# A change to a kernel

A Trainium2 kernel in raw Bass. Each change is traced through the code before it is run; then its result is given, and at the end why.

## The inputs

From the reference program:

~~~python
kernel_name = 'mk_vit_tower_d2_tok_img256_r4_6ba091'
~~~

The reference program's inputs, by name, type and shape:

~~~text
x: float32 [64, 3, 224, 224]
L0_tok_W: float32 [64, 768]
L0_tok_b: float32 [64]
L0_attn_Wq: float32 [512, 64]
L0_attn_Wk: float32 [64, 64]
L0_attn_Wv: float32 [64, 64]
L0_attn_Wo: float32 [64, 512]
L0_ffn_Wg: float32 [8, 64]
L0_ffn_bg: float32 [8]
L0_ffn_W1: float32 [8, 256, 64]
L0_ffn_b1: float32 [8, 256]
L0_ffn_W2: float32 [8, 64, 256]
L0_ffn_b2: float32 [8, 64]
L1_attn_ln1_g: float32 [64]
L1_attn_ln1_b: float32 [64]
L1_attn_Wx: float32 [64, 256]
L1_attn_bx: float32 [256]
L1_attn_Wq: float32 [32, 4]
L1_attn_Wk: float32 [32, 4]
L1_attn_Wv: float32 [32, 32]
L1_attn_Wo: float32 [256, 64]
L1_attn_bo: float32 [64]
L1_attn_ln2_g: float32 [64]
L1_attn_ln2_b: float32 [64]
L1_attn_W1: float32 [64, 256]
L1_attn_b1: float32 [256]
L1_attn_W2: float32 [256, 64]
L1_attn_b2: float32 [64]
L1_ffn_attention_mask: float32 [8, 1, 1, 1024]
L1_ffn_wr: float32 [64, 1]
L1_ffn_br: float32 [1]
L1_ffn_w1: float32 [64, 256]
L1_ffn_b1: float32 [256]
L1_ffn_w2: float32 [256, 64]
L1_ffn_b2: float32 [64]
~~~

## The kernel

This version passes the check below. Parts that the changes do not touch are left out, as marked.

~~~python
from contextlib import ExitStack
import numpy as np
import concourse.bass as bass
from concourse import mybir
F32 = mybir.dt.float32
F32R = mybir.dt.float32r
ALU = mybir.AluOpType
ACT = mybir.ActivationFunctionType
AX_X = mybir.AxisListType.X
C = 64
PATCH = 16
SIDE = 14
TOK = SIDE * SIDE
CH = TOK // 2
G = 4
PAIR = 2 * TOK
IMG_ROW = 64
HALF_PX = PATCH // 2
QUADS = 8
HEADS = 8
EXPERTS = 8
EP = EXPERTS // 2
HCH = 2 * EXPERTS
LH, LR, LD = 8, 4, 32
# ... lines 25 to 28 left out
LN = {"a": 3, "m": 4, "3": 3, "4": 3, "5": 3, "6": 3}
# ... lines 30 to 35 stand in the diff
    if isinstance(value, int) and value <= 0:
        return
    eng.wait_ge(sem, value)
def wait_apart(eng, waits, sem, value):
    at_least(eng, sem, value)
    if not isinstance(value, int):
        eng.sem_inc(waits, 1)
class Links:
    def __init__(self, eng, sem, j, n):
        self.eng, self.sem, self.base, self.n, self.k = eng, sem, j * n, n, 0
    def mark(self, ins):
        self.k += 1
        ins.then_inc(self.sem, 1)
    def wait(self):
        self.eng.wait_ge(self.sem, self.base + self.k)
    def link(self, ins):
        self.mark(ins)
# ... lines 53 to 60 stand in the diff
    NP = B // 2
    with ExitStack() as ctx:
# ... lines 63 to 66 left out
        bank = [ctx.enter_context(nc.psum_tensor(f"bank{i}", [128, 512], F32)) for i in range(8)]
        v_dram = nc.dram_tensor("v_scratch", (NP, 2, C, TOK), F32, kind="Internal").ap()
        ctx_dram = nc.dram_tensor("ctx_scratch", (NP, 2, TOK, HEADS * C), F32, kind="Internal").ap()
        ident = sb("ident", [128, 128])
# ... lines 71 to 76 left out
        half = sb("half", [CH, G])
# ... lines 78 to 82 left out
        w1_hi = sb("w1_hi", [128, HCH, 128], F32R)
        w1_lo = sb("w1_lo", [128, HCH, 128], F32R)
        w2_t = sb("w2_t", [128, EP, 2, 128])
        wqk_hi, wqk_lo = sb("wqk_hi", [128, 64], F32R), sb("wqk_lo", [128, 64], F32R)
        wxa = sb("wxa", [128, 2, C + 1])
        wx_dup = sb("wx_dup", [128, 2, 2 * C])
        bdq, bdk = sb("bdq", [128, 2, 32]), sb("bdk", [128, 2, 32])
        bdv = sb("bdv", [128, 128])
        vt = sb("vt", [128, 2, C + 1])
        u_w = sb("u_w", [C + 1, LH, C])
        q_bias = sb("q_bias", [CH, 32])
        k_bias = sb("k_bias", [32, 1])
        m1_hi, m1_lo = sb("m1_hi", [128, 256], F32R), sb("m1_lo", [128, 256], F32R)
        f1_hi, f1_lo = sb("f1_hi", [128, 256], F32R), sb("f1_lo", [128, 256], F32R)
        m1_bias = sb("m1_bias", [128, 2])
        wr_hi, wr_lo = sb("wr_hi", [128, CH], F32R), sb("wr_lo", [128, CH], F32R)
        m2_w, f2_w = sb("m2_w", [128, 2, C]), sb("f2_w", [128, 2, C])
        tok_b = sb("tok_b", [128, 1])
        g1_dup, g2_dup = sb("g1_dup", [128, 1]), sb("g2_dup", [128, 1])
        g1_aug = sb("g1_aug", [C + 1, 1])
        ln1b, ln2b = sb("ln1b", [C, 1]), sb("ln2b", [C, 1])
        bx_c = sb("bx_c", [128, 2])
        mb1_c, fb1_c = sb("mb1_c", [128, 2]), sb("fb1_c", [128, 2])
# ... lines 106 to 108 left out
        bo_b, mb2_b, fb2_b = sb("bo_b", [CH, C]), sb("mb2_b", [CH, C]), sb("fb2_b", [CH, C])
        br_b = sb("br_b", [CH, 1])
        wk_dup = sb("wk_dup", [C, 128])
        wv_n, wg_n = sb("wv_n", [C, 2 * C]), sb("wg_n", [EXPERTS, 2 * C])
        wx_n = sb("wx_n", [C, 256])
        wo1_n = sb("wo1_n", [128, 2, C])
        q1_n, k1_n, v1_n = sb("q1_n", [128, LR]), sb("k1_n", [128, LR]), sb("v1_n", [128, LD])
        m1_n, f1_n = sb("m1_n", [128, 256]), sb("f1_n", [128, 256])
        wr_n = sb("wr_n", [128, 1])
        h = sb("h", [CH, NP, G, C])
        x_sb = sb("x_sb", [128, SIDE, SIDE * PATCH])
# ... lines 120 to 136 left out
        prob_t = [sb(f"prob_t{c}", [128, 2 * HEADS * CH]) for c in range(2)]
        ctx_sb = [sb(f"ctx_sb{c}", [CH, HEADS * C]) for c in range(2)]
# ... lines 139 to 146 stand in the diff
        gs = sb("gs", [CH, G, EXPERTS])
# ... lines 148 to 157 left out
        x_m, x_l1, x_l2, x_l3 = (x_parts[:, k * PAIR:(k + 1) * PAIR] for k in range(4))
        turned = prob_t[0][0:CH, 0:3 * G * 2 * C].rearrange("p (k g d c) -> p k g d c", k=3, g=G, d=2)
        y_m, y_2, x4 = (turned[:, k] for k in range(3))
        tie_w = prob_t[1][0:CH, 0:G * TOK].rearrange("p (g t) -> p g t", g=G)
        w_b = prob_t[1][0:CH, G * TOK:G * TOK + PAIR]
        base3 = prob_t[1][0:CH, G * TOK + PAIR:G * TOK + PAIR + G * C].rearrange("p (g c) -> p g c", g=G)
        fx, h4, o_t, o_sb = (ctx_sb[k // 2][:, :].rearrange("p (k g c) -> p k g c", k=2, g=G)[:, k % 2] for k in range(4))
        hid2, hid3 = (ctx_r[0][m][:, :, :].rearrange("p (k m) t -> p k (m t)", k=2) for m in range(2))
# ... lines 166 to 179 left out
        w_i = sb("w_i", [CH, G])
        rank_w = sb("rank_w", [CH, G])
        w_sel = sb("w_sel", [CH, G])
        S = {}
# ... lines 184 to 190 stand in the diff
             "v_written v_ld0 v_ld1 g_ready g_kept scores_ready max_ready exp_done pt_ready pt_dve pt_act "
             "pv_ready pv_kept back_ready ctx_norm ctx_wr0 ctx_wr1 ctx_ld00 ctx_ld01 ctx_ld10 ctx_ld11 wo_ready wo_sum wo_turned wo_added recip_done")
        sems("sp_waits pe_waits dve_waits")
        sems("xm_t xm_hi xm_split gate_ready gate_link gate_exp comb_ready comb_stored cb_ready cb_stored ff1_ready "
# ... lines 195 to 197 left out
        sems("l2_xt l2_hi l2_split l2_ff l2_gelu l2_out l2_h4 l2_base")
        sems("l3_xt l3_hi l3_split l3_w l3_wb l3_wi l3_wis l3_rank l3_ff l3_gelu l3_out l3_t l3_mul l3_fin l3_base "
             "l3_stored")
        v_ld = (S["v_ld0"], S["v_ld1"])
        x_ld = (S["x_ld0"], S["x_ld1"])
# ... lines 203 to 209 stand in the diff
        def g_cols(g):
            c, m = g // 2, g % 2
            return slice(m * TOK + c * CH, m * TOK + (c + 1) * CH)
# ... lines 213 to 217 left out
        def free_slot(eng, kind, j, k):
            s = slot_of(kind, j, k) - 2
            while s >= -len(SLOTS):
                n, what = s // len(SLOTS), SLOTS[s % len(SLOTS)]
                before = n + (what[0] == "g")
                if 0 <= before < NP:
                    if what[0] == "g":
                        eng.wait_ge(S["g_kept"], 4 * before + 2 * int(what[1]) + 2)
                    else:
# ... lines 227 to 249 stand in the diff
                L.append((f1_n[k * C:(k + 1) * C, :], a["L1_ffn_w1"]))
                L.append((wr_n[k * C:(k + 1) * C, :], a["L1_ffn_wr"]))
# ... lines 252 to 269 left out
            L.append((fb1_c[:, :], a["L1_ffn_b1"].rearrange("(k p) -> p k", k=2)))
            L.append((f2_w[:, :, :], a["L1_ffn_w2"].rearrange("(k p) o -> p k o", k=2)))
# ... lines 272 to 292 stand in the diff
                sp.dma_start(ctx_dram[j, m, c * CH:(c + 1) * CH, :], ctx_sb[c][:, :]).then_inc(ctx_wr[c], 16)
            def read_ctx(j, m):
                for c in range(2):
                    wait_apart(sp, S["sp_waits"], ctx_wr[c], 16 * (2 * j + m + 1))
                at_least(sp, S["wo_ready"], j - 1)
                src = ctx_dram[j, m].rearrange("s n -> (s n)").rearrange("(k p t) -> p k t", k=4, t=TOK)
# ... lines 299 to 302 left out
            def read_v(j, m):
                wait_apart(sp, S["sp_waits"], S["v_written"], 16 * (j + 1))
                wait_apart(sp, S["sp_waits"], S["pv_ready"], 4 * j - 2 + 2 * m)
                src = v_dram[j, m].rearrange("o s -> (o s)").rearrange("(k p d) -> p k d", k=2, d=C)
                sp.dma_start(v_tok[:, m, :, :], src).then_inc(v_ld[m], 16)
            def body1(i, live):
                def at(lag, step, *args):
                    if live(lag):
                        step(i - lag, *args)
                at(4, write_ctx, 3)
                at(3, write_ctx, 0)
                at(3, read_v, 1)
# ... lines 315 to 323 stand in the diff
            for j in range(0, NP):
                sp.wait_ge(S["l3_fin"], j + 1)
                for c in range(2):
                    dst = out.rearrange("(j m) (c p) d -> j c p m d", m=2, c=2)[j, c]
                    sp.dma_start(dst, o_sb[:, 2 * c:2 * c + 2, :]).then_inc(S["l3_stored"], 16)
            sp.wait_ge(S["l3_stored"], 32 * NP)
        @block.gpsimd
        def _(pool):
# ... lines 332 to 355 left out
            def norm_apply(j, n):
                tt = nc.gpsimd.tensor_tensor
                scale = rstd[n][:, :].unsqueeze(2).to_broadcast([CH, G, C])
                pool.wait_ge(S[f"pow_{n}"], POW[n] * j + 2)
                if n == "3":
                    at_least(pool, S["l1_x3b"], j)
                    at_least(pool, S["ln_4"], LN["4"] * j)
                    dst = x3
                else:
                    at_least(pool, S["ln_m"], LN["m"] * j)
                    dst = centred
                tt(dst[:, :, :], h[:, j], mv[n][:, :, 0:1].to_broadcast([CH, G, C]),
                   ALU.subtract).then_inc(S[f"pow_{n}"], 1)
                pool.wait_ge(S[f"pow_{n}"], POW[n] * j + 3)
                if n == "3":
                    tt(x3[:, :, :], x3[:, :, :], scale, ALU.mult).then_inc(S["ln_3"], 1)
# ... lines 372 to 377 stand in the diff
                pool.wait_ge(S["l3_base"], j + 1)
                at_least(pool, S["l3_stored"], 32 * j)
                nc.gpsimd.tensor_tensor(o_sb[:, :, :], o_t[:, :, :], base3[:, :, :], ALU.add).then_inc(S["l3_fin"], 1)
            pool.wait_ge(S["consts_ready"], 14)
            def spread_x(j, k):
                m, half = k // 2, k % 2
                pool.wait_ge(x_ld[m], 48 * (j + 1))
                if k == 0:
# ... lines 386 to 393 stand in the diff
                def at(lag, step, *args):
                    if live(lag):
                        step(i - lag, *args)
                at(1, rstd_pow, "a")
                at(0, spread_x, 0)
# ... lines 399 to 405 stand in the diff
                if ep > 1:
                    pool.wait_ge(S["prod_sum"], 3 * j + ep - 1)
                nc.gpsimd.tensor_tensor(prod[:, 0, :], prod[:, 0, :], prod[:, ep, :],
                                        ALU.add).then_inc(S["prod_sum"], 1)
# ... lines 410 to 434 left out
                def at(lag, step, *args):
                    if live(lag):
                        step(i - lag, *args)
# ... lines 438 to 454 left out
        def _(pe):
            pe.wait_ge(S["w_first"], 16 * N_FIRST)
            pe.wait_ge(S["consts_ready"], 14)
            def begin(name, *needs):
                at_least(pe, S["setup_done"], idx[name] - 7)
                for n in needs:
                    pe.wait_ge(S["setup_done"], idx[n] + 1)
            def done(ins):
                ins.then_inc(S["setup_mm"], 1)
            def mm(o, l, r, start=True, stop=True):
                return nc.tensor.matmul(o, l, r, start=start, stop=stop)
            def flat(t):
                return t[:, :, :, :].rearrange("p g k c -> p g (k c)")
# ... lines 468 to 481 left out
            begin("wo")
            for k in range(4):
# ... lines 484 to 544 stand in the diff
            def tok_part(j, q0, q1):
                if q0 == 0:
                    pe.wait_ge(S["x_spread"], 4 * (j + 1))
# ... lines 548 to 561 left out
            def turn_norm(y, o, ln, j, ready):
                pe.wait_ge(S[ln], LN[ln[3:]] * (j + 1))
                for g in range(G):
                    last = nc.tensor.transpose(o[:, g_cols(g)], y[:, g, 0:2 * C], ident[0:CH, 0:CH])
                last.then_inc(S[ready], 1)
# ... lines 567 to 641 left out
            def body1(i, live):
                def at(lag, step, *args):
                    if live(lag):
                        step(i - lag, *args)
# ... lines 646 to 687 left out
                at(2, weigh_v, 1)
# ... lines 689 to 695 stand in the diff
                    o = bank[4][0:CH, PAIR + g * EXPERTS:PAIR + (g + 1) * EXPERTS]
                    mm(o, x_m[:, g_cols(g)], wg_hi[:, :], start=True, stop=False)
# ... lines 698 to 704 left out
            def spread_gate(j, ep):
                if ep == 0:
                    pe.wait_ge(S["comb_stored"], j + 1)
                else:
                    pe.wait_ge(S["cb_stored"], EP * j + ep)
                mm(bank[4][:, 0:PAIR], pick_r[:, ep, :], comb_t[:, :]).then_inc(S["cb_ready"], 1)
            def ff1(j, u):
                for q in (2 * u, 2 * u + 1):
# ... lines 713 to 719 stand in the diff
                    at_least(pe, S["moe_added"], j)
                at_least(pe, S["prod_done"], EP * j + ep - 1)
# ... lines 722 to 778 left out
            def mlp_in(j, k, b, start, ready, gelu, hi, lo, x):
                if k == 0:
                    pe.wait_ge(S[start], j + 1)
                else:
                    pe.wait_ge(S[gelu], 2 * j + 1)
                mm2(bank[b][:, 0:PAIR], hi[:, k * 128:(k + 1) * 128], lo[:, k * 128:(k + 1) * 128],
                    x[:, :]).then_inc(S[ready], 1)
            def mlp_out(j, b, gelu, hid_t, w, ready):
                pe.wait_ge(S[gelu], 2 * j + 2)
                for g in range(G):
                    for k in range(2):
                        last = mm(bank[b][0:CH, g * C:(g + 1) * C], hid_t[:, k, g_cols(g)], w[:, k, :],
                                  start=(k == 0), stop=(k == 1))
# ... lines 792 to 802 stand in the diff
                turn_norm(flat(y_m), bank[4], "ln_m", j, "xm_t")
# ... lines 804 to 806 left out
            def turn_l2(j):
                at_least(pe, S["l2_h4"], j)
# ... lines 809 to 815 stand in the diff
            def l2_in(j, k):
                mlp_in(j, k, 6, "l2_split", "l2_ff", "l2_gelu", m1_hi, m1_lo, x_l2)
# ... lines 818 to 826 stand in the diff
                        step(i - lag, *args)
# ... lines 828 to 831 left out
# ... lines 832 to 837 stand in the diff
# ... lines 838 to 840 left out
# ... lines 841 to 849 stand in the diff
# ... lines 850 to 862 left out
# ... lines 863 to 877 stand in the diff
                nc.scalar.activation(dst[:, :], bank[b][:, 0:PAIR], ACT.Copy).then_inc(S[hi], 1)
# ... lines 879 to 916 left out
            def body1(i, live):
                def at(lag, step, *args):
                    if live(lag):
                        step(i - lag, *args)
                at(3, exps, 1, 2)
                at(3, exps, 1, 3)
                at(3, exps, 2, 0)
                at(3, store_probs, 1, 1)
                at(3, exps, 2, 1)
                at(2, store_xt)
                at(3, exps, 2, 2)
                at(3, exps, 2, 3)
                at(3, store_probs, 1, 3)
                at(2, store_g, 0)
                at(2, store_g, 1)
                at(3, store_probs, 2, 1)
                at(3, exps, 3, 0)
                at(3, exps, 3, 1)
                at(2, store_g, 2)
                at(2, store_g, 3)
                at(3, store_probs, 2, 3)
                at(3, store_probs, 3, 1)
                at(3, exps, 3, 2)
                at(3, exps, 3, 3)
                at(2, exps, 0, 0)
                at(2, exps, 0, 1)
                at(3, store_probs, 3, 3)
                at(5, store_h1)
                at(2, exps, 0, 2)
                at(2, store_probs, 0, 1)
                at(2, exps, 0, 3)
                at(2, exps, 1, 0)
# ... lines 949 to 961 stand in the diff
                at_least(act, S["cb_ready"], EP * j)
                nc.scalar.activation(comb_t[:, :], bank[4][0:C, 0:PAIR], ACT.Copy).then_inc(S["comb_stored"], 1)
            def store_gate(j, ep):
                act.wait_ge(S["cb_ready"], EP * j + ep + 1)
# ... lines 966 to 984 left out
# ... lines 985 to 991 stand in the diff
                if k == 0:
                    at_least(act, S[out_sem], j)
                nc.scalar.activation(hid_t[:, k, :], bank[b][:, 0:PAIR], func,
                                     bias=bias[:, k:k + 1]).then_inc(S[done], 1)
# ... lines 996 to 1002 stand in the diff
                hi_part(j, x_l1, 5, "l1_xt", "l1_hi", "l1_q", j)
# ... lines 1004 to 1010 stand in the diff
                        step(i - lag, *args)
# ... lines 1012 to 1033 left out
                at(0, relu, 5)
# ... lines 1035 to 1040 stand in the diff
                at(0, store_gate, 1)
# ... lines 1042 to 1047 left out
        def _(dve):
            V = nc.vector
# ... lines 1050 to 1056 stand in the diff
            zero.mark(V.memset(comb2[:], 0.0))
            zero.mark(V.memset(n3[:, :, 2 * C:2 * C + 1], 1.0))
            zero.mark(V.memset(g1_aug[C:C + 1, :], 1.0))
            zero.wait()
# ... lines 1061 to 1063 left out
            def start(name):
                dve.wait_ge(S["setup_mm"], idx[name] + 1)
            def finish(ins):
                ins.then_inc(S["setup_done"], 1)
            def split(hi, lo, src, scalar):
                zero.link(V.tensor_scalar(hi, src, scalar, None, ALU.mult))
                return V.scalar_tensor_tensor(out=lo, in0=src, scalar=scalar, in1=hi.bitcast(F32), op0=ALU.mult,
                                              op1=ALU.subtract)
# ... lines 1072 to 1097 left out
            for b in range(2):
# ... lines 1099 to 1142 stand in the diff
                    wait_apart(dve, S["dve_waits"], S[f"ln_{n}"], LN[n] * j)
# ... lines 1144 to 1161 left out
            def lo_part(j, dst, b, hi, split_sem):
                dve.wait_ge(S[hi], j + 1)
                tt(dst[C:128, :], bank[b][C:128, 0:PAIR], dst[C:128, :].bitcast(F32),
                   ALU.subtract).then_inc(S[split_sem], 1)
# ... lines 1166 to 1213 left out
            def body1(i, live):
                def at(lag, step, *args):
                    if live(lag):
                        step(i - lag, *args)
# ... lines 1218 to 1253 left out
                at(2, neg_max, 3, 0)
# ... lines 1255 to 1261 stand in the diff
                if ep == 0:
                    at_least(dve, S["moe_ready"], j)
                V.scalar_tensor_tensor(out=prod[:, ep, :], in0=bank[2 + ep % 2][:, 0:PAIR], scalar=b2_c[:, ep:ep + 1],
                                       in1=comb_b[:, ep, :], op0=ALU.add, op1=ALU.mult).then_inc(S["prod_done"], 1)
# ... lines 1266 to 1321 left out
            def store(j, dst, src, ready, done, free=None):
                dve.wait_ge(S[ready], j + 1)
                if free:
                    at_least(dve, S[free], j)
                V.tensor_copy(dst, src).then_inc(S[done], 1)
# ... lines 1327 to 1346 left out
            def tokens(b):
                return bank[b][0:CH, 0:256].rearrange("p (g c) -> p g c", g=G)
# ... lines 1349 to 1354 left out
            def store_qm(j):
                store(j, q_t[:, :, :], bank[5][0:C, 0:TOK].rearrange("p (c t) -> p c t", c=2), "l1_m", "l1_qts",
                      "l1_attn")
# ... lines 1358 to 1364 stand in the diff
                at_least(dve, S["l2_base"], 2 * j)
                at_least(dve, S["ln_5"], LN["5"] * j)
                tt(fx[:, :, :], tokens(5), x3b[:, :, :], ALU.add).then_inc(S["l1_fx"], 1)
            def add_h4(j):
# ... lines 1369 to 1371 left out
                tt(h4[:, :, :], tokens(6), base2[:, :, :], ALU.add).then_inc(S["l2_h4"], 1)
# ... lines 1373 to 1379 stand in the diff
                    ln_stats(n, j, lambda g: h[:, j, g, :], "wo_added", j + 1)
# ... lines 1381 to 1398 left out
            def lo_l1(j):
                lo_part(j, x_l1, 5, "l1_hi", "l1_split")
# ... lines 1401 to 1407 stand in the diff
                        step(i - lag, *args)
# ... lines 1409 to 1412 left out
                at(2, weigh, 2)
# ... lines 1414 to 1425 stand in the diff
                at(3, store_m)
# ... lines 1427 to 1437 left out
                at(4, norm_apply, "6")
# ... lines 1439 to 1445 stand in the diff
        "L1_attn_ln2_b", "L1_attn_W1", "L1_attn_b1", "L1_attn_W2", "L1_attn_b2", "L1_ffn_attention_mask", "L1_ffn_wr",
# ... lines 1447 to 1466 left out
~~~

## The check

Each version is built for the chip and then run in the instruction-level simulator with its race detector on. The run must end, and the outputs must be finite and agree with the reference within bounds. A version can fail by a data race, a semaphore race, a deadlock, NaN or inf, wrong values, a read of memory that it has not written, or a refusal by the build. The simulator fills memory that was never written with NaN and refuses most reads of bytes that still belong to an earlier tile.

## Change 1, to the kernel above

~~~diff
--- before.py
+++ after.py
@@ -30,6 +30,7 @@
 POW = {n: 3 if n in POOL_NORMS else 2 for n in LN}
 DEPTH1 = 5
 WO_AFTER = 3
+FF1_BANK = (1, 7)
 KEPT = 5
 DEPTH = 5
 def at_least(eng, sem, value):
@@ -53,8 +54,8 @@
         self.wait()
     def end(self):
         assert self.k == self.n, (self.k, self.n)
-def run_lagged(eng, pairs, depth, body):
-    for i in range(pairs + depth):
+def run_lagged(eng, pairs, depth, body, first=0, end=None):
+    for i in range(first, pairs + depth if end is None else end):
         body(i, lambda lag, i=i: 0 <= i - lag < pairs)
 def vit_tower(nc, a, out):
     B = a["x"].shape[0]
@@ -139,8 +140,10 @@
         ctx_r = [[sb(f"ctx_r{b}{m}", [128, 4, TOK]) for m in range(2)] for b in range(2)]
         hid = sb("hid", [128, 2, 4, PAIR])
         x_px = hid[:, :, :, :].rearrange("p a b t -> p (a b t)").rearrange("p (m q t) -> p m q t", m=2, q=HALF_PX)
-        w1_n = hid[:, :, :, :].rearrange("p a b t -> p (a b t)")[:, 0:HCH * 2 * C].rearrange("p (q c) -> p q c", q=HCH)
-        w2_n = prob_t[1][:, 0:EP * 256].rearrange("p (q n) -> p q n", q=EP)
+        spare = [ctx_r[k // 2][k % 2][:, :, :].rearrange("p k t -> p (k t)") for k in range(4)]
+        w1_in = [spare[k][:, 0:n * 128].rearrange("p (q c) -> p q c", q=n) for k, n in enumerate((6, 6, 4))]
+        w2_in = (spare[3][:, 0:3 * 256].rearrange("p (q n) -> p q n", q=3),
+                 spare[2][:, 512:512 + 256].rearrange("p (q n) -> p q n", q=1))
         wtok_n = prob[0][0:C, 0:3 * PATCH * PATCH]
         wq_n = prob[1][0:C, 0:2 * HEADS * C].rearrange("p (n c) -> p n c", n=HEADS)
         wo_n = prob_t[0][0:C, 0:512]
@@ -184,7 +187,7 @@
         def sems(names):
             for n in names.split():
                 S[n] = sem(n)
-        sems("w_first w_loaded consts_ready zeroed setup_mm setup_done setup_link")
+        sems("w_first w_ffn w_loaded consts_ready zeroed setup_mm setup_done setup_link")
         for n in NORMS:
             sems(f"ln_{n} pow_{n}")
         sems("x_ld0 x_ld1 x_spread tok_ready tok_stored h0_ready xt_ready xt_stored v_ready v_stored "
@@ -203,7 +206,7 @@
         ctx_wr, ctx_ld = (S["ctx_wr0"], S["ctx_wr1"]), ((S["ctx_ld00"], S["ctx_ld01"]), (S["ctx_ld10"], S["ctx_ld11"]))
         GATE_LINKS, KLINKS, QLINKS = 12, 3, 6
         SETUP = ["tok0", "tok1", "a0", "a1", "wv", "wo", "wg", "w1_0", "w1_1", "w1_2", "w1_3", "w2_0", "w2_1",
-                 "wx", "bfull", "wqk", "qb", "kb", "vt", "u0", "u1", "u2", "u3", "b1m"]
+                 "wx", "bfull", "wqk", "qb", "kb", "vt", "u"]
         idx = {n: k for k, n in enumerate(SETUP)}
         def sbank(name):
             return bank[idx[name] % 8]
@@ -227,23 +230,33 @@
                         eng.wait_ge(S["exp_done"], 16 * before + 2 * int(what[1]) + 2)
                     return
                 s -= 2
-        N_FIRST = 13
-        def weight_loads():
-            col = lambda v: v.rearrange("(p a) -> p a", a=1)
-            L = []
-            L.append((wtok_n, a["L0_tok_W"]))
+        def col(v):
+            return v.rearrange("(p a) -> p a", a=1)
+        def first_loads():
+            L = [(wtok_n, a["L0_tok_W"])]
             for k in range(2):
                 w = slice(k * C, (k + 1) * C)
                 L.append((wq_n[:, :, w], a["L0_attn_Wq"].rearrange("(n o) c -> o n c", n=HEADS)))
+                L.append((wk_dup[:, k * C:(k + 1) * C], a["L0_attn_Wk"]))
                 L.append((wv_n[:, w], a["L0_attn_Wv"]))
+                L.append((tok_b[k * C:(k + 1) * C, :], col(a["L0_tok_b"])))
+            L.append((wo_n, a["L0_attn_Wo"]))
+            return L
+        def expert_loads():
+            L = []
+            for k in range(2):
+                w = slice(k * C, (k + 1) * C)
+                w1 = a["L0_ffn_W1"].rearrange("e (k p) c -> p (e k) c", k=2)
+                for n in range(3):
+                    L.append((w1_in[n][:, :, w], w1[:, 6 * n:min(6 * n + 6, HCH)]))
                 L.append((wg_n[:, w], a["L0_ffn_Wg"]))
-                L.append((w1_n[:, :, w], a["L0_ffn_W1"].rearrange("e (k p) c -> p (e k) c", k=2)))
-                L.append((wk_dup[:, k * C:(k + 1) * C], a["L0_attn_Wk"]))
-            L.append((wo_n, a["L0_attn_Wo"]))
-            L.append((w2_n, a["L0_ffn_W2"].rearrange("(q r) d n -> (r d) q n", r=2)))
-            assert len(L) == N_FIRST
+            w2 = a["L0_ffn_W2"].rearrange("(q r) d n -> (r d) q n", r=2)
+            L.append((w2_in[0], w2[:, 0:3]))
+            L.append((w2_in[1], w2[:, 3:4]))
+            return L
+        def late_loads():
+            L = []
             for k in range(2):
-                L.append((tok_b[k * C:(k + 1) * C, :], col(a["L0_tok_b"])))
                 L.append((g1_dup[k * C:(k + 1) * C, :], col(a["L1_attn_ln1_g"])))
                 L.append((g2_dup[k * C:(k + 1) * C, :], col(a["L1_attn_ln2_g"])))
                 L.append((m1_n[k * C:(k + 1) * C, :], a["L1_attn_W1"]))
@@ -272,21 +285,26 @@
             L.append((fb2_b[:, :], a["L1_ffn_b2"].partition_broadcast(CH)))
             L.append((br_b[:, :], a["L1_ffn_br"].partition_broadcast(CH)))
             return L
-        N_LOADS = len(weight_loads())
+        N_FIRST, N_FFN, N_LATE = len(first_loads()), len(expert_loads()), len(late_loads())
+        def load_x(eng, j, m):
+            for ch in range(3):
+                p = IMG_ROW * m + PATCH * ch
+                src = a["x"].rearrange("(j m) c (r q) w -> j m c q r w", m=2, q=PATCH)[j, m, ch]
+                eng.dma_start(x_sb[p:p + PATCH, :, :], src).then_inc(x_ld[m], 16)
+        def load_weights(eng, k):
+            for n, loads in (("w_first", first_loads()), ("w_ffn", expert_loads()), ("w_loaded", late_loads())):
+                for dst, src in loads[k::2]:
+                    eng.dma_start(dst, src).then_inc(S[n], 16)
         block = ctx.enter_context(nc.Block())
         @block.sync
         def _(sp):
+            load_x(sp, 0, 0)
             with nc.allow_non_contiguous_dma(reason="bias vectors, a few kB in all"):
-                for k, (dst, src) in enumerate(weight_loads()):
-                    if k % 2 == 0:
-                        sp.dma_start(dst, src).then_inc(S["w_first" if k < N_FIRST else "w_loaded"], 16)
-            sp.wait_ge(S["zeroed"], 2)
-            def load_x(j, m):
-                at_least(sp, S["x_spread"], 4 * j - 2 + 2 * m if j else 0)
-                for ch in range(3):
-                    p = IMG_ROW * m + PATCH * ch
-                    src = a["x"].rearrange("(j m) c (r q) w -> j m c q r w", m=2, q=PATCH)[j, m, ch]
-                    sp.dma_start(x_sb[p:p + PATCH, :, :], src).then_inc(x_ld[m], 16)
+                load_weights(sp, 0)
+            def next_x(j, m):
+                if j > 0:
+                    sp.wait_ge(S["x_spread"], 4 * j - 2 + 2 * m)
+                    load_x(sp, j, m)
             def write_ctx(j, u):
                 m, c = u // 2, u % 2
                 wait_apart(sp, S["sp_waits"], S["ctx_norm"], 4 * j + u + 1)
@@ -315,9 +333,9 @@
                 at(2, write_v)
                 at(2, read_v, 0)
                 at(4, read_ctx, 1)
-                at(0, load_x, 0)
+                at(0, next_x, 0)
                 at(3, write_ctx, 1)
-                at(0, load_x, 1)
+                at(0, next_x, 1)
                 at(3, read_ctx, 0)
                 at(3, write_ctx, 2)
             run_lagged(sp, NP, DEPTH1, body1)
@@ -372,6 +390,8 @@
                 else:
                     at_least(pool, S["xm_t"], j)
                     for k in range(2):
+                        if j == 0 and k == 0:
+                            pool.wait_ge(S["pv_ready"], 4 * NP - 1)
                         tt(y_m[:, :, k, :], centred[:, :, :], scale, ALU.mult).then_inc(S["ln_m"], 1)
             def finish_pair(j):
                 pool.wait_ge(S["l3_mul"], j + 1)
@@ -386,8 +406,8 @@
                     at_least(pool, S["tok_ready"], j)
                     at_least(pool, S["ln_a"], LN["a"] * j)
                 at_least(pool, S["x_spread"], 4 * j + k)
-                src = x_sb[IMG_ROW * m:IMG_ROW * (m + 1), :, :].rearrange("p r (c q) -> p r c q", q=PATCH)
-                dst = x_px[IMG_ROW * half:IMG_ROW * (half + 1), m, :, :].rearrange("p q (r c) -> p r c q", r=SIDE)
+                src = x_sb[IMG_ROW * m:IMG_ROW * m + 48, :, :].rearrange("p r (c q) -> p r c q", q=PATCH)
+                dst = x_px[IMG_ROW * half:IMG_ROW * half + 48, m, :, :].rearrange("p q (r c) -> p r c q", r=SIDE)
                 nc.gpsimd.tensor_copy(dst, src[:, :, :, HALF_PX * half:HALF_PX * (half + 1)])\
                     .then_inc(S["x_spread"], 1)
             def body1(i, live):
@@ -399,7 +419,7 @@
                 at(0, spread_x, 1)
                 at(0, spread_x, 2)
                 at(0, spread_x, 3)
-            pool.wait_ge(S["setup_done"], idx["w1_3"] + 1)
+            pool.wait_ge(S["zeroed"], 2)
             run_lagged(pool, NP, DEPTH1, body1)
             def sum_experts(j, ep):
                 pool.wait_ge(S["prod_done"], EP * j + ep + 1)
@@ -484,61 +504,23 @@
                 last = nc.tensor.transpose(sbank("wo")[:, k * C:(k + 1) * C], wo_n[:, k * 128:(k + 1) * 128],
                                            ident[0:C, 0:C])
             done(last)
+            pe.wait_ge(S["w_ffn"], 16 * N_FFN)
             begin("wg")
             done(nc.tensor.transpose(sbank("wg")[:, 0:EXPERTS], wg_n[:, :], ident[0:EXPERTS, 0:EXPERTS]))
             for b in range(4):
                 begin(f"w1_{b}")
                 for k in range(4):
                     last = nc.tensor.transpose(sbank(f"w1_{b}")[:, k * 128:(k + 1) * 128],
-                                               w1_n[:, 4 * b + k, :], ident[:, :])
+                                               w1_in[(4 * b + k) // 6][:, (4 * b + k) % 6, :], ident[:, :])
                 done(last)
             for b in range(2):
                 begin(f"w2_{b}")
                 for k in range(4):
                     ep, hc = 2 * b + k // 2, k % 2
                     last = nc.tensor.transpose(sbank(f"w2_{b}")[:, k * 128:(k + 1) * 128],
-                                               w2_n[:, ep, hc * 128:(hc + 1) * 128], ident[:, :])
+                                               w2_in[ep // 3][:, ep % 3, hc * 128:(hc + 1) * 128], ident[:, :])
                 done(last)
-            pe.wait_ge(S["w_loaded"], 16 * (N_LOADS - N_FIRST))
-            begin("wx")
-            for k in range(2):
-                last = nc.tensor.transpose(sbank("wx")[:, k * C:(k + 1) * C], wx_n[:, k * 128:(k + 1) * 128],
-                                           ident[0:C, 0:C])
-            done(last)
-            begin("bfull")
-            for k in range(2):
-                last = mm(sbank("bfull")[:, k:k + 1], wx_n[:, k * 128:(k + 1) * 128], ln1b[:, :])
-            done(last)
-            begin("wqk", "wx", "bfull")
-            for t, bd in enumerate((bdq, bdk)):
-                for k in range(2):
-                    last = mm(sbank("wqk")[:, t * 32:(t + 1) * 32], wx_dup[:, k, :], bd[:, k, :],
-                              start=(k == 0), stop=(k == 1))
-            done(last)
-            begin("qb")
-            for k in range(2):
-                last = mm(sbank("qb")[0:CH, 0:32], wxa[:, k, C:C + 1].to_broadcast([128, CH]), bdq[:, k, :],
-                          start=(k == 0), stop=(k == 1))
-            done(last)
-            begin("kb")
-            for k in range(2):
-                last = mm(sbank("kb")[0:32, 0:1], bdk[:, k, :], wxa[:, k, C:C + 1], start=(k == 0), stop=(k == 1))
-            done(last)
-            begin("vt")
-            for k in range(2):
-                last = mm(sbank("vt")[:, k * (C + 1):(k + 1) * (C + 1)], bdv[:, :], wxa[:, k, :])
-            done(last)
-            for i in range(4):
-                begin(f"u{i}", "vt")
-                r = slice(LD * i, LD * (i + 1))
-                for k in range(2):
-                    last = mm(sbank(f"u{i}")[0:C + 1, k * C:(k + 1) * C], vt[r, k, :], wo1_n[r, k, :])
-                done(last)
-            begin("b1m")
-            for k in range(2):
-                last = mm(sbank("b1m")[:, k:k + 1], m1_n[0:C, k * 128:(k + 1) * 128], ln2b[:, :])
-            done(last)
-            pe.wait_ge(S["setup_done"], len(SETUP) + 1)
+            pe.wait_ge(S["setup_done"], idx["w2_1"] + 1)
             def mm2(o, hi, lo, x):
                 mm(o, hi, x, start=True, stop=False)
                 return mm(o, lo, x, start=False, stop=True)
@@ -689,7 +671,46 @@
                 at(2, turn_probs, 2, 2)
                 at(2, turn_probs, 2, 3)
                 at(1, g_mm, 1)
-            run_lagged(pe, NP, DEPTH1, body1)
+            run_lagged(pe, NP, DEPTH1, body1, 0, NP + DEPTH1 - 2)
+            def first_of(*needs):
+                for n in needs:
+                    pe.wait_ge(S["setup_done"], idx[n] + 1)
+            def setup_wx():
+                pe.wait_ge(S["w_loaded"], 16 * N_LATE)
+                for k in range(2):
+                    last = nc.tensor.transpose(bank[5][:, k * C:(k + 1) * C], wx_n[:, k * 128:(k + 1) * 128],
+                                               ident[0:C, 0:C])
+                done(last)
+                for k in range(2):
+                    mm(bank[6][:, k:k + 1], wx_n[:, k * 128:(k + 1) * 128], ln1b[:, :])
+                for k in range(2):
+                    last = mm(bank[6][:, 2 + k:3 + k], m1_n[0:C, k * 128:(k + 1) * 128], ln2b[:, :])
+                done(last)
+            def setup_qkv():
+                first_of("wx", "bfull")
+                for t, bd in enumerate((bdq, bdk)):
+                    for k in range(2):
+                        last = mm(bank[5][:, t * 32:(t + 1) * 32], wx_dup[:, k, :], bd[:, k, :],
+                                  start=(k == 0), stop=(k == 1))
+                done(last)
+                for k in range(2):
+                    last = mm(bank[6][0:CH, 0:32], wxa[:, k, C:C + 1].to_broadcast([128, CH]), bdq[:, k, :],
+                              start=(k == 0), stop=(k == 1))
+                done(last)
+                for k in range(2):
+                    last = mm(bank[2][0:32, 0:1], bdk[:, k, :], wxa[:, k, C:C + 1], start=(k == 0), stop=(k == 1))
+                done(last)
+                for k in range(2):
+                    last = mm(bank[3][:, k * (C + 1):(k + 1) * (C + 1)], bdv[:, :], wxa[:, k, :])
+                done(last)
+            U_BANK = (5, 6, 2, 3)
+            def setup_u():
+                first_of("wqk", "qb", "kb", "vt")
+                for i in range(4):
+                    r = slice(LD * i, LD * (i + 1))
+                    for k in range(2):
+                        last = mm(bank[U_BANK[i]][0:C + 1, k * C:(k + 1) * C], vt[r, k, :], wo1_n[r, k, :])
+                done(last)
             def gate_mm(j):
                 pe.wait_ge(S["xm_split"], j + 1)
                 for g in range(G):
@@ -713,7 +734,7 @@
                     if q == 0:
                         pe.wait_ge(S["xm_split"], j + 1)
                     at_least(pe, S["relu_done"], HCH * j + q - 1)
-                    mm2(bank[q % 2][:, 0:PAIR], w1_hi[:, q, :], w1_lo[:, q, :], x_m[:, :]).then_inc(S["ff1_ready"], 1)
+                    mm2(bank[FF1_BANK[q % 2]][:, 0:PAIR], w1_hi[:, q, :], w1_lo[:, q, :], x_m[:, :]).then_inc(S["ff1_ready"], 1)
             def ff2(j, ep):
                 pe.wait_ge(S["relu_done"], HCH * j + 4 * ep + 4)
                 if ep == 0:
@@ -792,11 +813,11 @@
                 last.then_inc(S[ready], 1)
             def l3_w(j):
                 pe.wait_ge(S["l3_split"], j + 1)
-                mm2(bank[7][0:CH, 0:PAIR], wr_hi[:, :], wr_lo[:, :], x_l3[:, :]).then_inc(S["l3_w"], 1)
+                mm2(bank[0][0:CH, 0:PAIR], wr_hi[:, :], wr_lo[:, :], x_l3[:, :]).then_inc(S["l3_w"], 1)
             def l3_wi(j):
                 wait_apart(pe, S["pe_waits"], S["l3_wb"], j + 1)
                 for g in range(G):
-                    last = nc.tensor.transpose(bank[7][0:CH, 400 + g:401 + g], w_b[0:1, g_cols(g)], ident[0:1, 0:1])
+                    last = nc.tensor.transpose(bank[0][0:CH, 400 + g:401 + g], w_b[0:1, g_cols(g)], ident[0:1, 0:1])
                 last.then_inc(S["l3_wi"], 1)
             def turn_xm(j):
                 at_least(pe, S["cb_stored"], EP * j)
@@ -809,7 +830,7 @@
                 turn_norm(flat(y_2), bank[6], "ln_5", j, "l2_xt")
             def turn_l3(j):
                 at_least(pe, S["l3_t"], j)
-                turn_norm(flat(x4), bank[7], "ln_6", j, "l3_xt")
+                turn_norm(flat(x4), bank[0], "ln_6", j, "l3_xt")
             def l1_qm(j):
                 l1_qt(j)
                 l1_m(j)
@@ -818,9 +839,9 @@
             def l2_out(j):
                 mlp_out(j, 6, "l2_gelu", hid2, m2_w, "l2_out")
             def l3_in(j, k):
-                mlp_in(j, k, 7, "l3_wis", "l3_ff", "l3_gelu", f1_hi, f1_lo, x_l3)
+                mlp_in(j, k, 0, "l3_wis", "l3_ff", "l3_gelu", f1_hi, f1_lo, x_l3)
             def l3_out(j):
-                mlp_out(j, 7, "l3_gelu", hid3, f2_w, "l3_out")
+                mlp_out(j, 0, "l3_gelu", hid3, f2_w, "l3_out")
             def body2(i, live):
                 def at(lag, step, *args):
                     if live(lag):
@@ -832,6 +853,8 @@
                 at(5, l3_w)
                 at(4, l2_in, 1)
                 at(1, ff1, 0)
+                if i == 1:
+                    setup_wx()
                 at(3, l1_g)
                 at(2, moe_out)
                 at(5, l3_wi)
@@ -841,9 +864,15 @@
                 at(1, ff1, 2)
                 at(5, l3_in, 0)
                 at(1, turn_gate)
+                if i == 1:
+                    setup_qkv()
                 at(3, l1_mt)
                 at(1, ff1, 3)
+                if i == 1:
+                    body1(NP + DEPTH1 - 1, lambda lag: lag == DEPTH1)
                 at(1, spread_gate, 0)
+                if i == 1:
+                    setup_u()
                 at(3, l1_attn)
                 at(1, ff2, 0)
                 at(1, ff1, 4)
@@ -863,15 +892,22 @@
                 at(1, ff1, 7)
                 at(0, turn_xm)
                 at(4, turn_l3)
+            pe.wait_ge(S["exp_done"], 16 * NP)
+            run_lagged(pe, NP, DEPTH, body2, 0, 1)
+            run_lagged(pe, NP, DEPTH1, body1, NP + DEPTH1 - 2, NP + DEPTH1 - 1)
+            pe.wait_ge(S["pt_dve"], 8 * NP)
+            pe.wait_ge(S["pt_act"], 8 * NP)
+            pe.wait_ge(S["ctx_norm"], 4 * NP)
+            run_lagged(pe, NP, DEPTH, body2, 1, 2)
             pe.wait_ge(S["wo_added"], NP)
-            run_lagged(pe, NP, DEPTH, body2)
+            first_of("u")
+            run_lagged(pe, NP, DEPTH, body2, 2, NP + DEPTH)
         @block.scalar
         def _(act):
+            load_x(act, 0, 1)
             with nc.allow_non_contiguous_dma(reason="bias vectors, a few kB in all"):
-                for k, (dst, src) in enumerate(weight_loads()):
-                    if k % 2 == 1:
-                        act.dma_start(dst, src).then_inc(S["w_first" if k < N_FIRST else "w_loaded"], 16)
-            act.wait_ge(S["w_loaded"], 16 * (N_LOADS - N_FIRST))
+                load_weights(act, 1)
+            act.wait_ge(S["w_first"], 16 * N_FIRST)
             def hi_part(j, dst, b, ready, hi, free, free_at):
                 act.wait_ge(S[ready], j + 1)
                 at_least(act, S[free], free_at)
@@ -949,13 +985,14 @@
                 at(1, store_tok)
                 at(2, exps, 1, 1)
                 at(2, store_probs, 0, 3)
-            run_lagged(act, NP, DEPTH1, body1)
+            run_lagged(act, NP, DEPTH1, body1, 0, NP + DEPTH1 - 1)
+            act.wait_ge(S["w_loaded"], 16 * N_LATE)
             def relu(j, q):
                 ep = q // 4
                 act.wait_ge(S["ff1_ready"], HCH * j + q + 1)
                 if q % 4 == 0:
                     at_least(act, S["ff2_ready"], EP * j + ep - 1)
-                nc.scalar.activation(hid[:, ep % 2, q % 4, :], bank[q % 2][:, 0:PAIR], ACT.Relu,
+                nc.scalar.activation(hid[:, ep % 2, q % 4, :], bank[FF1_BANK[q % 2]][:, 0:PAIR], ACT.Relu,
                                      bias=b1_c[:, q:q + 1]).then_inc(S["relu_done"], 1)
             def store_comb(j):
                 act.wait_ge(S["comb_ready"], j + 1)
@@ -985,7 +1022,7 @@
             def router_bias(j):
                 act.wait_ge(S["l3_w"], j + 1)
                 at_least(act, S["l3_rank"], 5 * j)
-                nc.scalar.activation(w_b[:, :], bank[7][0:CH, 0:PAIR], ACT.Identity,
+                nc.scalar.activation(w_b[:, :], bank[0][0:CH, 0:PAIR], ACT.Identity,
                                      bias=br_b[:, :]).then_inc(S["l3_wb"], 1)
             def gelu(j, k, b, ff, done, hid_t, bias, func, out_sem):
                 act.wait_ge(S[ff], 2 * j + k + 1)
@@ -996,7 +1033,7 @@
             def l2_gelu(j, k):
                 gelu(j, k, 6, "l2_ff", "l2_gelu", hid2, m1_bias, ACT.Gelu, "l2_out")
             def l3_gelu(j, k):
-                gelu(j, k, 7, "l3_ff", "l3_gelu", hid3, fb1_c, ACT.Gelu_apprx_tanh, "l3_out")
+                gelu(j, k, 0, "l3_ff", "l3_gelu", hid3, fb1_c, ACT.Gelu_apprx_tanh, "l3_out")
             def hi_xm(j):
                 hi_part(j, x_m, 4, "xm_t", "xm_hi", "ff1_ready", HCH * j)
             def hi_l1(j):
@@ -1004,7 +1041,7 @@
             def hi_l2(j):
                 hi_part(j, x_l2, 6, "l2_xt", "l2_hi", "l2_ff", 2 * j)
             def hi_l3(j):
-                hi_part(j, x_l3, 7, "l3_xt", "l3_hi", "l3_ff", 2 * j)
+                hi_part(j, x_l3, 0, "l3_xt", "l3_hi", "l3_ff", 2 * j)
             def body2(i, live):
                 def at(lag, step, *args):
                     if live(lag):
@@ -1035,6 +1072,8 @@
                 at(0, store_comb)
                 at(0, relu, 6)
                 at(0, relu, 7)
+                if i == 0:
+                    body1(NP + DEPTH1 - 1, lambda lag: lag == DEPTH1)
                 at(0, store_gate, 0)
                 at(4, l3_gelu, 0)
                 at(0, relu, 8)
@@ -1050,7 +1089,7 @@
             def tt(o, x, y, op):
                 return V.tensor_tensor(o, x, y, op)
             for m in range(2):
-                V.memset(x_sb[IMG_ROW * m + 32:IMG_ROW * (m + 1), :, :], 0.0).then_inc(S["zeroed"], 1)
+                V.memset(hid[IMG_ROW * m + 32:IMG_ROW * (m + 1), :, :, :], 0.0).then_inc(S["zeroed"], 1)
             zero = Links(dve, S["setup_link"], 0, 0)
             for t in (w_tok[:], bdq[:], bdk[:], bdv[:], m_bd[:]):
                 zero.mark(V.memset(t, 0.0))
@@ -1099,44 +1138,47 @@
                 start(f"w2_{b}")
                 finish(V.tensor_copy(w2_t[:, 2 * b:2 * b + 2, :, :].rearrange("p q k n -> p (q k n)"),
                                      sbank(f"w2_{b}")[:, :]))
-            dve.wait_ge(S["w_loaded"], 16 * (N_LOADS - N_FIRST))
-            for i in range(4):
-                r = slice(LD * i, LD * (i + 1))
-                for k in range(2):
-                    n = 4 * k + i
-                    zero.mark(V.tensor_copy(bdq[r, k, n * LR:(n + 1) * LR], q1_n[r, :]))
-                    zero.mark(V.tensor_copy(bdk[r, k, n * LR:(n + 1) * LR], k1_n[r, :]))
-                zero.mark(V.tensor_copy(bdv[r, r], v1_n[r, :]))
-            zero.wait()
-            start("wx")
-            wx_t = sbank("wx")[:, 0:2 * C].rearrange("p (k c) -> p k c", k=2)
-            zero.mark(V.tensor_copy(wx_dup[:, :, 0:C], wx_t))
-            zero.mark(V.tensor_copy(wx_dup[:, :, C:2 * C], wx_t))
-            finish(V.tensor_copy(wxa[:, :, 0:C], wx_t))
-            start("bfull")
-            finish(tt(wxa[:, :, C], sbank("bfull")[:, 0:2], bx_c[:, :], ALU.add))
-            start("wqk")
-            finish(split(wqk_hi[:, :], wqk_lo[:, :], sbank("wqk")[:, 0:64], g1_dup[:, 0:1]))
-            start("qb")
-            finish(V.tensor_copy(q_bias[:, :], sbank("qb")[0:CH, 0:32]))
-            start("kb")
-            finish(V.tensor_copy(k_bias[:, :], sbank("kb")[0:32, 0:1]))
-            start("vt")
-            finish(V.tensor_copy(vt[:, :, :], sbank("vt")[:, 0:2 * (C + 1)].rearrange("p (k c) -> p k c", k=2)))
-            for i in range(4):
-                start(f"u{i}")
-                finish(V.tensor_scalar(u_w[:, i::4, :],
-                                       sbank(f"u{i}")[0:C + 1, 0:2 * C].rearrange("p (k o) -> p k o", k=2),
-                                       g1_aug[:, 0:1], None, ALU.mult))
-            start("b1m")
-            zero.mark(tt(m1_bias[:, :], sbank("b1m")[:, 0:2], mb1_c[:, :], ALU.add))
-            split_m = split(m1_hi[:, :], m1_lo[:, :], m1_n[:, :], g2_dup[:, 0:1])
-            zero.mark(split_m)
-            zero.mark(split(f1_hi[:, :], f1_lo[:, :], f1_n[:, :], 1.0))
-            zero.link(V.tensor_copy(wr_hi[:, :], wr_n[:, 0:1].to_broadcast([128, CH])))
-            finish(tt(wr_lo[:, :], wr_n[:, 0:1].to_broadcast([128, CH]), wr_hi[:, :].bitcast(F32), ALU.subtract))
-            zero.wait()
-            V.engine_nop().then_inc(S["setup_done"], 1)
+            def setup_bd():
+                dve.wait_ge(S["w_loaded"], 16 * N_LATE)
+                for i in range(4):
+                    r = slice(LD * i, LD * (i + 1))
+                    for k in range(2):
+                        n = 4 * k + i
+                        zero.mark(V.tensor_copy(bdq[r, k, n * LR:(n + 1) * LR], q1_n[r, :]))
+                        zero.mark(V.tensor_copy(bdk[r, k, n * LR:(n + 1) * LR], k1_n[r, :]))
+                    zero.mark(V.tensor_copy(bdv[r, r], v1_n[r, :]))
+                zero.mark(split(m1_hi[:, :], m1_lo[:, :], m1_n[:, :], g2_dup[:, 0:1]))
+                zero.mark(split(f1_hi[:, :], f1_lo[:, :], f1_n[:, :], 1.0))
+                zero.link(V.tensor_copy(wr_hi[:, :], wr_n[:, 0:1].to_broadcast([128, CH])))
+                zero.mark(tt(wr_lo[:, :], wr_n[:, 0:1].to_broadcast([128, CH]), wr_hi[:, :].bitcast(F32), ALU.subtract))
+                zero.wait()
+            def setup_wx():
+                start("wx")
+                wx_t = bank[5][:, 0:2 * C].rearrange("p (k c) -> p k c", k=2)
+                zero.mark(V.tensor_copy(wx_dup[:, :, 0:C], wx_t))
+                zero.mark(V.tensor_copy(wx_dup[:, :, C:2 * C], wx_t))
+                finish(V.tensor_copy(wxa[:, :, 0:C], wx_t))
+                start("bfull")
+                zero.mark(tt(m1_bias[:, :], bank[6][:, 2:4], mb1_c[:, :], ALU.add))
+                finish(tt(wxa[:, :, C], bank[6][:, 0:2], bx_c[:, :], ALU.add))
+            def setup_qkv():
+                start("wqk")
+                finish(split(wqk_hi[:, :], wqk_lo[:, :], bank[5][:, 0:64], g1_dup[:, 0:1]))
+                start("qb")
+                finish(V.tensor_copy(q_bias[:, :], bank[6][0:CH, 0:32]))
+                start("kb")
+                finish(V.tensor_copy(k_bias[:, :], bank[2][0:32, 0:1]))
+                start("vt")
+                finish(V.tensor_copy(vt[:, :, :], bank[3][:, 0:2 * (C + 1)].rearrange("p (k c) -> p k c", k=2)))
+            def setup_u():
+                start("u")
+                for i in range(4):
+                    last = V.tensor_scalar(u_w[:, i::4, :],
+                                           bank[(5, 6, 2, 3)[i]][0:C + 1, 0:2 * C].rearrange("p (k o) -> p k o", k=2),
+                                           g1_aug[:, 0:1], None, ALU.mult)
+                    if i < 3:
+                        zero.mark(last)
+                finish(last)
             def ln_stats(n, j, src, ready, ready_at):
                 wait_apart(dve, S["dve_waits"], S[ready], ready_at)
                 if n in POOL_NORMS:
@@ -1255,7 +1297,8 @@
                 at(2, neg_max, 3, 1)
                 at(2, store_probs, 2, 0)
                 at(2, store_pv, 1)
-            run_lagged(dve, NP, DEPTH1, body1)
+            run_lagged(dve, NP, DEPTH1, body1, 0, NP + DEPTH1 - 2)
+            setup_bd()
             def weigh(j, ep):
                 dve.wait_ge(S["ff2_ready"], EP * j + ep + 1)
                 dve.wait_ge(S["cb_stored"], EP * j + ep + 1)
@@ -1358,7 +1401,7 @@
                 store(j, m_t[:, :, :, :].rearrange("p m n r -> p n m r"),
                       bank[5][0:C, 320:384].rearrange("p (n m r) -> p n m r", n=LH, m=2), "l1_m", "l1_ms", "l1_mt")
             def store_w_i(j):
-                store(j, w_i[:, :], bank[7][0:CH, 400:404], "l3_wi", "l3_wis")
+                store(j, w_i[:, :], bank[0][0:CH, 400:404], "l3_wi", "l3_wis")
             def add_fx(j):
                 dve.wait_ge(S["l1_attn"], j + 1)
                 dve.wait_ge(S["l1_x3b"], j + 1)
@@ -1373,7 +1416,7 @@
             def add_b2(j):
                 dve.wait_ge(S["l3_out"], j + 1)
                 at_least(dve, S["l3_fin"], j)
-                tt(o_t[:, :, :], tokens(7), fb2_b[:, :].unsqueeze(1).to_broadcast([CH, G, C]),
+                tt(o_t[:, :, :], tokens(0), fb2_b[:, :].unsqueeze(1).to_broadcast([CH, G, C]),
                    ALU.add).then_inc(S["l3_t"], 1)
             def norm_stats(j, n):
                 if n == "m":
@@ -1401,7 +1444,7 @@
             def lo_l2(j):
                 lo_part(j, x_l2, 6, "l2_hi", "l2_split")
             def lo_l3(j):
-                lo_part(j, x_l3, 7, "l3_hi", "l3_split")
+                lo_part(j, x_l3, 0, "l3_hi", "l3_split")
             def body2(i, live):
                 def at(lag, step, *args):
                     if live(lag):
@@ -1414,12 +1457,18 @@
                 at(3, store_k_t)
                 at(2, weigh, 3)
                 at(1, gate_scores)
+                if i == 1:
+                    setup_wx()
                 at(0, norm_stats, "m")
                 at(3, store_kx)
                 at(2, add_experts)
                 at(5, store_w_i)
                 at(2, norm_stats, "3")
                 at(1, gate_weights)
+                if i == 1:
+                    setup_qkv()
+                    body1(NP + DEPTH1 - 1, lambda lag: lag == DEPTH1)
+                    setup_u()
                 at(4, add_h4)
                 at(3, store_qm)
                 at(4, norm_stats, "6")
@@ -1439,7 +1488,9 @@
                 at(2, q_shift)
                 at(5, add_b2)
                 at(3, lo_l2)
-            run_lagged(dve, NP, DEPTH, body2)
+            run_lagged(dve, NP, DEPTH, body2, 0, 1)
+            run_lagged(dve, NP, DEPTH1, body1, NP + DEPTH1 - 2, NP + DEPTH1 - 1)
+            run_lagged(dve, NP, DEPTH, body2, 1, NP + DEPTH)
 _INS = ["x", "L0_tok_W", "L0_tok_b", "L0_attn_Wq", "L0_attn_Wk", "L0_attn_Wv", "L0_attn_Wo", "L0_ffn_Wg", "L0_ffn_bg",
         "L0_ffn_W1", "L0_ffn_b1", "L0_ffn_W2", "L0_ffn_b2", "L1_attn_ln1_g", "L1_attn_ln1_b", "L1_attn_Wx",
         "L1_attn_bx", "L1_attn_Wq", "L1_attn_Wk", "L1_attn_Wv", "L1_attn_Wo", "L1_attn_bo", "L1_attn_ln2_g",
~~~

### Trace

1. The diff in order.
- `FF1_BANK = (1, 7)`; `run_lagged` gains `first` and `end`.
- `w1_n`/`w2_n` leave `hid` and `prob_t[1]` for `w1_in`/`w2_in` in the `ctx_r` tiles.
- New semaphore `w_ffn`; `SETUP` merges `u0..u3` into `u` and drops `b1m`.
- Loads split into first, expert and late; x pair 0 is loaded at once from SP and ACT.
- Pool: a `pv_ready` wait before `y_m`; `spread_x` copies 48 rows; the start wait becomes `zeroed`.
- PE: the late setup becomes `setup_wx`, `setup_qkv`, `setup_u` inside `body2` at i == 1, on banks 5, 6, 2, 3; the phases overlap.
- l3 moves from bank 7 to bank 0; ff1 moves from 0/1 to 1/7.
- ACT and DVE get matching splits; the DVE memset moves from `x_sb` to `hid`.

2. Do the new staging tiles fit? A `ctx_r` tile holds 4*196 = 784 floats per partition. `w1_in` takes 768, 768 and 512; `w2_in` takes 3*256 = 768 in `spare[3]` and columns 512:768 of `spare[2]`. Loads cover q 0:6, 6:12, 12:16, and PE reads `[(4b+k)//6][(4b+k)%6]`; q = 15 gives tile 2, slot 3. w2 ep = 3 gives tile 1, slot 0. They agree. Each load has its PE reader behind `pe.wait_ge(S["w_ffn"], 16 * N_FFN)`, with N_FFN = 2*(3+1)+2 = 10. The later `read_ctx` writes to these tiles follow `ctx_wr`, hence `ctx_norm`, hence PE work issued after the transposes.

3. First loads: 1 + 2*4 + 1 = 10, and PE waits 16*10. `tok_b` is now among them, and ACT waits `w_first` before its loops. That order holds.

4. Are rows 48..63 of each half of `x_px` defined? `hid` has 2*4*392 = 3136 columns and `x_px` has 2*8*196 = 3136, so the memsets on partitions 32:64 and 96:128 cover all of them. Pool waits `zeroed` >= 2 before writing rows 0:48 and 64:112. PE waits `x_spread`. No unwritten byte is left, and the 48-row accesses start at partitions 0 and 64.

5. Does the x load race? For j = 0 nothing else writes `x_sb`. For j = 1, m = 0 the wait is `x_spread` >= 2, both copies of that half; m = 1 waits for 4. `x_ld[1]` gets 48 from ACT, then SP's increments only after pool has consumed them. The semaphore has one ordered history.

6. Setup counts: `w2_1` has idx 12, then wx 13, bfull 14, wqk 15, qb 16, kb 17, vt 18, u 19. PE's `done` calls are 2, 4 and 1; DVE's `finish` calls are wx, bfull, then wqk, qb, kb, vt, then u. They match one for one. `m1_bias` is marked before the wqk split, whose `zero.link` waits for every earlier mark. `setup_bd` ends in `zero.wait()`, so the other late weights are complete too.

7. Which `body1` steps run at NP+DEPTH1-1 = NP+4? Live lags satisfy NP+4-lag < NP, so lag 5 and pair NP-1; the lambda selects exactly that. PE and DVE run it in `body2` i = 1, ACT in i = 0. ACT's lag 0 relu pairs with PE's lag 1 ff1. ACT reaches it after relu 6 and 7, PE after `ff1, 3` (q 6 and 7). That fits. DVE `norm_stats "m"` at i = 1 wants `wo_added` >= 2 before the last pair is added, so NP must be at least 3. `NP = B // 2` and x is [64, 3, 224, 224], so NP is 32 and this is met.

8. `y_m` lies in `prob_t[0]`. Pool waits `pv_ready` >= 4*NP-1, that is units 0, 1 and 2 of the last pair. Unit 2 appears to be the last for c = 0; `weigh_v` is left out, so this rests on `m, c = u // 2, u % 2` in `write_ctx`. It is plausible, with no contradiction printed.

9. Banks 5, 6, 2, 3 at PE i = 1. The l1 and l2 steps on 5 and 6 need lag 2 or more, dead at i = 1. Before i = 2 stands `first_of("u")`, which orders DVE's reads of those banks before any later iteration. Banks 2 and 3 are different: who writes them within i = 1?
DVE `weigh` reads `bank[2 + ep % 2][:, 0:PAIR]` after `ff2_ready`, so `ff2(j, ep)` produces into bank 2 for ep = 0 and bank 3 for ep = 1.

10. PE program order at i = 1, as printed: `at(1, ff1, 3)`, `body1(...)`, `at(1, spread_gate, 0)`, `setup_u()`, `at(3, l1_attn)`, `at(1, ff2, 0)`. The l1_attn step is dead (1-3 < 0). So `ff2(0, 0)` follows `setup_u` directly.
`setup_u` first waits `first_of("wqk", "qb", "kb", "vt")`, so `setup_done` >= 19: DVE has read the qkv results. It then writes bank 5, 6, 2, 3 at `[0:65, 0:128]` and increments `setup_mm` to 20.
DVE reads those only after `start("u")`, in four `tensor_scalar` instructions, `bank[(5, 6, 2, 3)[i]][0:C + 1, 0:2 * C]`, and only the last raises `setup_done` to 20.

11. What holds `ff2(0, 0)` back? Its printed waits are `relu_done` >= HCH*0 + 0 + 4 = 4; `moe_added` with value 0, which `at_least` skips; and `prod_done` with 0+0-1 = -1, skipped. `relu_done` >= 4 was already implied: ff1 q = 7 waited for `relu_done` >= 6. None involves `setup_done` 20. `spread_gate` stands before `setup_u`, so its `comb_stored` wait cannot cover reads of data not yet produced. ff2's lines after 721 are left out; the printed waits already include its bank-free wait, `prod_done`.

12. So PE may write bank 2, columns 0:392, while DVE has not yet read u's third part from the same bank. DVE does banks 5 and 6 first, making the gap wider. The Trainium skill's PSUM page says that a TensorE write and a VectorE access on one bank and quadrant at once collide, and it asks for a semaphore guard by bank. TensorE order does not order DVE's read. The same holds for bank 3: `ff2(0, 1)` has `prod_done` >= 0, skipped, and `relu_done` >= 8, from ACT, which says nothing about DVE's `setup_u`. On bank 2 the conflict needs no unusual schedule.

13. Banks 1/7 and 0: relu reads `FF1_BANK[q % 2]` as ff1 writes it, and every printed l3 reader names bank 0. The renaming is consistent. Phase 1's use of banks 0, 1 and 7 is mostly left out; `ctx_norm`, `pt_dve` and `pt_act` waits stand before PE i = 1.

14. Weighing: staging, counts and renamed banks close on printed lines. Open is hidden lag placement. The unguarded reuse of bank 2 by `ff2(0, 0)` after `setup_u`, against DVE's read in its `setup_u`, is on every schedule an unordered write after read. The forecast is a data race in PSUM; wrong `u_w` values would be only its consequence.

Verdict before the run: it fails with a data race (chance of passing: 14 in 100).

### Result

The version failed with a data race.

~~~text
PsumBankConflict: PSUM bank conflict (core 0): DVE READ(bank2) and the earlier PE WRITE(bank2) both use PSUM bank 2, partitions 0-31, and nothing orders them: the earlier instruction is PE instruction #5424 and engine DVE is only synchronized with PE instructions through #5423.
Prior Instruction I-11709 :  PE Matmult wait:S[relu_done]>=4 out=[dt.float32@bank2_set:[[512, 64], [1, 392]]] in=[dt.float32@hid_set:[[3136, 128], [1, 392]], dt.float32@w2_t_set:[[1024, 128], [1, 64]]] start_tensor_calc=True stop_tensor_calc=False tile_size=(128, 64) tile_position=(0, 0) 
Current Instruction I-27804 : DVE TensorScalarPtr out=[dt.float32@u_w_set+128:[[512, 65], [256, 2], [1, 64]]] in=[dt.float32@bank2_set:[[512, 65], [1, 128]], dt.float32@g1_aug_set:[[1, 65], [1, 1]]] op0=AluOpType.mult reverse0=False op1=AluOpType.bypass reverse1=False apply_transpose=False is_tensor_scalar_addr=False is_scalar_tensor_tensor=False is_tensor_tensor_scan=False negate_second_output=False  update:S[setup_link]++1
~~~

## Trying a fix

Steps 11 and 12 found it: PE #5424, waiting only `relu_done` >= 4, is `ff2(0, 0)` on bank 2; DVE, ordered through #5423, still reads u there. PE needs `setup_done` >= 20 before `ff2`; one wait after `setup_u()` covers bank 3 too.

~~~diff
--- before.py
+++ after.py
@@ -874,4 +874,5 @@
                 if i == 1:
                     setup_u()
+                    first_of("u")
                 at(3, l1_attn)
                 at(1, ff2, 0)
~~~

The wait holds `ff2(0, 0)` and `ff2(0, 1)` until DVE's last `tensor_scalar` has read its bank. A deadlock would need DVE to require `ff2` before its `setup_u`; printed order puts `gate_weights`, `setup_qkv`, the last `body1` and `setup_u` together, and `weigh(0, 0)` needs the gate first. Left-out `body1` banks and later pairs may still hide a second fault, but a pass is likely. Chance of passing: 84 in 100.

The patched version passed the check.

The run confirms that the added wait cures the race, though the patched version was not run on a chip. The order is needed; what goes is the overlap of DVE's u reads with PE's `ff2`. The unchanged `first_of("u")` before i = 2 is now redundant. The wait could also end PE's `setup_u`. The forecast's gate-before-`weigh(0, 0)` order rests partly on left-out lines; the pass agrees with it.

## Why change 1 failed

The rule, from the PSUM page: accesses by two engines to one bank and quadrant need a semaphore between them, and a wait placed after the second access cannot supply it. Before change 1, `pe.wait_ge(S["setup_done"], len(SETUP) + 1)` held PE until the whole setup was read. A chip is exposed too: `ff2` can overwrite data not yet read, or collide (not run).

The trace in hindsight. The forecast was right, and steps 10 to 12 decided it. ACT does not wait for `w_first` before its loads. It issues `load_x(act, 0, 1)` and `load_weights(act, 1)` first and then waits; the other order would hang, since half of the first loads come from ACT.

The failing run shows that the left-out rest of `ff2` supplies no earlier guard for bank 2. The bank 3 pair of step 12 is not in the message; the same wait covers it in the patched version.

Step 8 rests on the left-out `weigh_v`, step 9 on unseen lags and banks of the l1 and l2 steps, and step 13 on the unseen phase 1 use of banks 0, 1 and 7.

To carry over. When setup work is moved into a pipelined loop and borrows PSUM banks, find the first later access by another engine to each borrowed bank and quadrant, and check that a wait ahead of it on that engine, its own or an earlier one, proves that the setup result has been read. A wait before the next iteration does not cover accesses later in the same one.
